# Cross-attention stage: reordering of the ScalarE, VectorE and TensorE work within a head slot, with matching changes to the piece order and the semaphore count formulas

A Trainium2 kernel in raw Bass, reviewed for correctness before it was run.

## The reference

~~~python
import numpy as np
import jax
import jax.numpy as jnp
def _softmax(x, axis=-1):
    return jax.nn.softmax(x, axis=axis)
def _gelu(x):
    return jax.nn.gelu(x, approximate=True)
def _silu(x):
    return jax.nn.silu(x)
def _sigmoid(x):
    return jax.nn.sigmoid(x)
def _layernorm(x, axis=-1, eps=1e-05):
    m = jnp.mean(x, axis=axis, keepdims=True)
    v = jnp.var(x, axis=axis, keepdims=True)
    return (x - m) / jnp.sqrt(v + eps)
def _scatter_add(tgt, idx, src, axis=0):
    return tgt.at[idx].add(src)
def _segment_sum(src, seg, n):
    return jax.ops.segment_sum(src, seg, n)
kernel_name = 'mk_pixart_seq_d1_seqx_r2_af0890'
def setup_inputs(seed: int=0):
    np.random.seed(seed)
    _w = jnp.asarray
    def _rec_inputs():
        import jax
        import jax.numpy as jnp
        _rk = jax.random.key(seed)
        x = -0.0002928 + 1 * jax.random.normal(jax.random.fold_in(_rk, 1), (16, 100, 512), jnp.float32)
        _lenS = 100 - jax.random.randint(jax.random.fold_in(_rk, 7), (16,), 0, max(1, 100 // 4) + 1, jnp.int32)
        _lenS2 = 722 - jax.random.randint(jax.random.fold_in(_rk, 8), (16,), 0, max(1, 722 // 4) + 1, jnp.int32)
        cond_1024 = 0.0061147 + 1.02565 * jax.random.normal(jax.random.fold_in(_rk, 11), (16, 512), jnp.float32)
        _ctx_1024P = jax.random.normal(jax.random.fold_in(_rk, 12), (16, 16, 512), jnp.float32)
        _ctx_1024c = jax.random.dirichlet(jax.random.fold_in(_rk, 512), 0.3 * jnp.ones((16,), jnp.float32), (16, 722))
        _ctx_1024t = jnp.einsum('bsk,bkd->bsd', _ctx_1024c, _ctx_1024P)
        _ctx_1024t = _ctx_1024t * jax.lax.rsqrt(jnp.mean(jnp.square(_ctx_1024t)) + 1e-12) * 0.953939
        ctx_1024 = -0.00265004 + 0.998804 * (_ctx_1024t + 0.3 * jax.random.normal(jax.random.fold_in(_rk, 612), (16, 722, 512), jnp.float32))
        return (x, cond_1024, ctx_1024)
    x, cond_1024, ctx_1024 = _rec_inputs()
    def _L0_xcond_setup():
        import jax, jax.numpy as jnp
        import numpy as np
        LN_EPS = 1e-06
        def _ln(x):
            mu = jnp.mean(x, axis=-1, keepdims=True)
            var = jnp.var(x, axis=-1, keepdims=True)
            return (x - mu) * jax.lax.rsqrt(var + LN_EPS)
        key = jax.random.key(seed)
        H, NH = (512, 16)
        B, N, S = (4, 512, 77)
        MLP = int(H * 4.0)
        ks = jax.random.split(key, 20)
        s = 1.0 / np.sqrt(H)
        return {'x': jax.random.normal(ks[0], (B, N, H), jnp.float32), 'c': jax.random.normal(ks[1], (B, H), jnp.float32), 'context': jax.random.normal(ks[2], (B, S, H), jnp.float32), 'W_mod': jax.random.normal(ks[3], (H, 6 * H), jnp.float32) * s, 'b_mod': jnp.zeros((6 * H,), jnp.float32), 'W_qkv': jax.random.normal(ks[4], (H, 3 * H), jnp.float32) * s, 'b_qkv': jnp.zeros((3 * H,), jnp.float32), 'W_proj': jax.random.normal(ks[5], (H, H), jnp.float32) * s, 'b_proj': jnp.zeros((H,), jnp.float32), 'W_qc': jax.random.normal(ks[6], (H, H), jnp.float32) * s, 'b_qc': jnp.zeros((H,), jnp.float32), 'W_kvc': jax.random.normal(ks[7], (H, 2 * H), jnp.float32) * s, 'b_kvc': jnp.zeros((2 * H,), jnp.float32), 'W_cproj': jax.random.normal(ks[8], (H, H), jnp.float32) * s, 'b_cproj': jnp.zeros((H,), jnp.float32), 'W_mlp1': jax.random.normal(ks[9], (H, MLP), jnp.float32) * s, 'b_mlp1': jnp.zeros((MLP,), jnp.float32), 'W_mlp2': jax.random.normal(ks[10], (MLP, H), jnp.float32) * (1.0 / np.sqrt(MLP)), 'b_mlp2': jnp.zeros((H,), jnp.float32)}
    _L0_xcond_all = _L0_xcond_setup()
    _L0_xcond_in = {k: v for k, v in _L0_xcond_all.items() if k in ('W_mod', 'b_mod', 'W_qkv', 'b_qkv', 'W_proj', 'b_proj', 'W_qc', 'b_qc', 'W_kvc', 'b_kvc', 'W_cproj', 'b_cproj', 'W_mlp1', 'b_mlp1', 'W_mlp2', 'b_mlp2')}
    del _L0_xcond_all
    return {'x': x, 'cond_1024': cond_1024, 'ctx_1024': ctx_1024, 'L0_xcond_W_mod': _L0_xcond_in['W_mod'], 'L0_xcond_b_mod': _L0_xcond_in['b_mod'], 'L0_xcond_W_qkv': _L0_xcond_in['W_qkv'], 'L0_xcond_b_qkv': _L0_xcond_in['b_qkv'], 'L0_xcond_W_proj': _L0_xcond_in['W_proj'], 'L0_xcond_b_proj': _L0_xcond_in['b_proj'], 'L0_xcond_W_qc': _L0_xcond_in['W_qc'], 'L0_xcond_b_qc': _L0_xcond_in['b_qc'], 'L0_xcond_W_kvc': _L0_xcond_in['W_kvc'], 'L0_xcond_b_kvc': _L0_xcond_in['b_kvc'], 'L0_xcond_W_cproj': _L0_xcond_in['W_cproj'], 'L0_xcond_b_cproj': _L0_xcond_in['b_cproj'], 'L0_xcond_W_mlp1': _L0_xcond_in['W_mlp1'], 'L0_xcond_b_mlp1': _L0_xcond_in['b_mlp1'], 'L0_xcond_W_mlp2': _L0_xcond_in['W_mlp2'], 'L0_xcond_b_mlp2': _L0_xcond_in['b_mlp2']}
def reference(x, cond_1024, ctx_1024, L0_xcond_W_mod, L0_xcond_b_mod, L0_xcond_W_qkv, L0_xcond_b_qkv, L0_xcond_W_proj, L0_xcond_b_proj, L0_xcond_W_qc, L0_xcond_b_qc, L0_xcond_W_kvc, L0_xcond_b_kvc, L0_xcond_W_cproj, L0_xcond_b_cproj, L0_xcond_W_mlp1, L0_xcond_b_mlp1, L0_xcond_W_mlp2, L0_xcond_b_mlp2):
    import jax
    import jax.numpy as jnp
    def _L0_xcond_ref(x, c, context, W_mod, b_mod, W_qkv, b_qkv, W_proj, b_proj, W_qc, b_qc, W_kvc, b_kvc, W_cproj, b_cproj, W_mlp1, b_mlp1, W_mlp2, b_mlp2):
        import jax, jax.numpy as jnp
        import numpy as np
        LN_EPS = 1e-06
        def _ln(x):
            mu = jnp.mean(x, axis=-1, keepdims=True)
            var = jnp.var(x, axis=-1, keepdims=True)
            return (x - mu) * jax.lax.rsqrt(var + LN_EPS)
        B, N, H = x.shape
        NH = 16
        hd = H // NH
        scale = hd ** (-0.5)
        c_proj = jax.nn.silu(c) @ W_mod + b_mod
        shift_a, scale_a, gate_a, shift_m, scale_m, gate_m = jnp.split(c_proj, 6, axis=-1)
        def modulate(t, shift, sc):
            return t * (1 + sc[:, None]) + shift[:, None]
        x_norm = modulate(_ln(x), shift_a, scale_a)
        qkv = x_norm @ W_qkv + b_qkv
        q, k, v = jnp.split(qkv, 3, axis=-1)
        q = q.reshape(B, N, NH, hd).transpose(0, 2, 1, 3)
        k = k.reshape(B, N, NH, hd).transpose(0, 2, 1, 3)
        v = v.reshape(B, N, NH, hd).transpose(0, 2, 1, 3)
        attn_w = jax.nn.softmax(jnp.einsum('bhqd,bhkd->bhqk', q, k) * scale, axis=-1)
        attn_out = jnp.einsum('bhqk,bhkd->bhqd', attn_w, v)
        attn_out = attn_out.transpose(0, 2, 1, 3).reshape(B, N, H)
        attn_out = attn_out @ W_proj + b_proj
        x = x + gate_a[:, None] * attn_out
        S = context.shape[1]
        q_c = _ln(x) @ W_qc + b_qc
        kv_c = _ln(context) @ W_kvc + b_kvc
        k_c, v_c = jnp.split(kv_c, 2, axis=-1)
        q_c = q_c.reshape(B, N, NH, hd).transpose(0, 2, 1, 3)
        k_c = k_c.reshape(B, S, NH, hd).transpose(0, 2, 1, 3)
        v_c = v_c.reshape(B, S, NH, hd).transpose(0, 2, 1, 3)
        c_attn_w = jax.nn.softmax(jnp.einsum('bhqd,bhsd->bhqs', q_c, k_c) * scale, axis=-1)
        c_attn_out = jnp.einsum('bhqs,bhsd->bhqd', c_attn_w, v_c)
        c_attn_out = c_attn_out.transpose(0, 2, 1, 3).reshape(B, N, H)
        c_attn_out = c_attn_out @ W_cproj + b_cproj
        x = x + c_attn_out
        x_norm2 = modulate(_ln(x), shift_m, scale_m)
        h = jax.nn.gelu(x_norm2 @ W_mlp1 + b_mlp1)
        h = h @ W_mlp2 + b_mlp2
        x = x + gate_m[:, None] * h
        return x
    x = _L0_xcond_ref(x, cond_1024, ctx_1024, L0_xcond_W_mod, L0_xcond_b_mod, L0_xcond_W_qkv, L0_xcond_b_qkv, L0_xcond_W_proj, L0_xcond_b_proj, L0_xcond_W_qc, L0_xcond_b_qc, L0_xcond_W_kvc, L0_xcond_b_kvc, L0_xcond_W_cproj, L0_xcond_b_cproj, L0_xcond_W_mlp1, L0_xcond_b_mlp1, L0_xcond_W_mlp2, L0_xcond_b_mlp2)
    return x
_drawn_inputs = setup_inputs
def setup_inputs(seed=0):
    import zlib
    import numpy as np
    out = dict(_drawn_inputs(seed))
    spreads = {'L0_xcond_b_mod': (0.0, 0.1),
     'L0_xcond_b_qkv': (0.0, 0.1),
     'L0_xcond_b_proj': (0.0, 0.1),
     'L0_xcond_b_qc': (0.0, 0.572),
     'L0_xcond_b_kvc': (0.0, 0.1),
     'L0_xcond_b_cproj': (0.0, 0.1),
     'L0_xcond_b_mlp1': (0.0, 0.1),
     'L0_xcond_b_mlp2': (0.0, 0.1)}
    factors = {}
    for name, (base, spread) in spreads.items():
        noise = np.random.default_rng([zlib.crc32(name.encode()), seed]).standard_normal(out[name].shape)
        drawn = base * np.exp(spread * noise) if base else spread * noise
        out[name] = jnp.asarray(drawn.astype(out[name].dtype))
    for name, factor in factors.items():
        out[name] = (out[name] * factor).astype(out[name].dtype)
    return out
~~~

## The kernel before

This version passed the check below.

Parts that the change does not touch are left out, as marked.

~~~python
from contextlib import ExitStack
import concourse.bass as bass
from concourse import mybir
F32 = mybir.dt.float32
F32R = mybir.dt.float32r
I32 = mybir.dt.int32
ALU = mybir.AluOpType
ACT = mybir.ActivationFunctionType
AX = mybir.AxisListType
P = 128
B, N, D = 16, 100, 512
S = 722
NH, HD = 16, 32
MLP = 4 * D
FC = D // P
MC = MLP // P
GROUP_BATCHES = 4
GROUPS = B // GROUP_BATCHES
GT = GROUP_BATCHES * N
SCALE = float(HD) ** -0.5
LN_EPS = 1e-6
RSQRT_SEED = 0x5F3759DF
NEWTON_ROUNDS = 3
SEED_STEPS = 3
NEWTON_STEPS = 1 + 4 * NEWTON_ROUNDS
BIAS_OF = {}
# ... lines 27 to 31 left out
BIAS_COLS = _at
# ... lines 33 to 62 left out
class Shared:
    def __init__(self, nc, ctx):
        def sb(name, shape, dt=F32):
            return ctx.enter_context(nc.sbuf_tensor(name, shape, dt))
# ... lines 67 to 74 left out
        self.consts = ctx.enter_context(nc.semaphore("consts"))
        self.kv_landed = [ctx.enter_context(nc.semaphore(f"kv_landed{i}")) for i in range(2)]
# ... lines 77 to 79 left out
def self_attention_stage(nc, sh, dram):
    GJ = GROUP_BATCHES
    UNITS = 2 * GJ
    chunks = [("mod", 0), ("mod", 1), ("qkv", 0), ("qkv", 1), ("qkv", 2), ("mod", 2), ("proj", 0), ("qc", 0)]
    with ExitStack() as ctx:
        def sb(name, shape, dt=F32):
            return ctx.enter_context(nc.sbuf_tensor(name, shape, dt))
        def sem(name):
            return ctx.enter_context(nc.semaphore(name))
        bank = ctx.enter_context(nc.psum_tensor("bank1", [P, 8, 512], F32))
# ... lines 90 to 171 left out
        def _(pe):
# ... lines 173 to 188 left out
            with pe.Fori(0, GROUPS) as g:
# ... lines 190 to 227 left out
                def turn_probs(u):
                    pe.wait_ge(exp_done, UNITS * g + u + 1)
                    if u == 0:
                        pe.wait_ge(xm_ready, GJ * g + GJ)
                    else:
                        pe.wait_ge(p_copied, UNITS * g + u)
                    for h in range(8):
# ... lines 235 to 255 left out
                for u in range(UNITS):
# ... lines 257 to 260 left out
                    turn_probs(u)
                    if u >= 3 and u % 2:
                        turn_att((u - 3) // 2)
                weigh(UNITS - 1)
# ... lines 265 to 279 left out
                for j in range(GJ):
                    pe.wait_ge(ln_b, GJ * g + j + 1)
                    if j < 2:
                        pe.wait_ge(p_copied, UNITS * g + UNITS)
                    else:
                        pe.wait_ge(xn_lo, GJ * g + j - 1)
                    for f in range(FC):
# ... lines 287 to 296 left out
        def _(act):
# ... lines 298 to 306 left out
            with act.Fori(0, GROUPS) as g:
# ... lines 308 to 322 left out
                def copy_probs(u):
                    act.wait_ge(p_turned, UNITS * g + u + 1)
                    act.wait_ge(pv_mm, UNITS * g + (u - 1 if u >= 2 else 0))
                    act.activation(prob_t[u % 2][:], bank[0:N, 4:6, 0:4 * N], ACT.Copy).then_inc(p_copied, 1)
                for u in range(UNITS):
# ... lines 328 to 332 left out
                for f in range(FC):
                    act.wait_ge(proj_mm, FC * g + f + 1)
                    act.wait_ge(x1_ready, FC * g + (f - 1 if f >= 2 else 0))
                    for j in range(GJ):
                        last = act.activation(gated[f % 2][:, j * N:(j + 1) * N], bank[:, f, j * N:(j + 1) * N],
# ... lines 338 to 343 left out
                for f in range(FC):
                    act.wait_ge(q_mm, FC * g + f + 1)
                    act.wait_ge(q_split, 2 * FC * g + (2 * f - 2 if f >= 2 else 0))
                    act.activation(q32[f % 2][:], bank[:, f, 0:GT], ACT.Identity, bias=sh.b_qc_scaled[:, f:f + 1],
                                   scale=SCALE).then_inc(q32_done, 1)
        @block.vector
        def _(dve):
# ... lines 351 to 353 left out
            for k, (kind, q) in enumerate(chunks):
                if kind == "mod":
# ... lines 356 to 359 left out
                    m += 1
                else:
                    dve.wait_ge(w_hi_done, w + 1)
                    sl = slice(q * 512, (q + 1) * 512)
# ... lines 364 to 371 left out
            with dve.Fori(0, GROUPS) as g:
# ... lines 373 to 396 left out
                def soften(u):
# ... lines 398 to 400 left out
                    dve.wait_ge(top_done, UNITS * g + u + 1)
                    dve.wait_ge(p_turned, UNITS * g + (u - 1 if u >= 2 else 0))
                    dve.tensor_tensor(prob[u % 2][:].rearrange("p (b h) k -> p b h k", b=2), s,
                                      top[:, u % 2, :].rearrange("p (b h) -> p b h", b=2).unsqueeze(3).to_broadcast([N, 2, 4, N]),
                                      ALU.subtract).then_inc(sub_done, 1)
                def normalise(u):
                    o = bank[0:N, 6, 0:8 * (HD + 1)].rearrange("p (h d) -> p h d", h=8)
                    heads = att[(u // 2) % 2][:].rearrange("p (f q r d) -> p q r f d", f=4, q=2, r=2)[:, u % 2]
# ... lines 409 to 411 left out
                    dve.wait_ge(recip_done, UNITS * g + u + 1)
                    dve.wait_ge(att_turned, GJ * g + (j - 1 if j >= 2 else 0))
                    dve.tensor_tensor(heads, o[:, :, 0:HD].rearrange("p (r f) d -> p r f d", r=2),
                                      recip[:, u % 2, :].rearrange("p (r f) -> p r f", r=2).unsqueeze(3).to_broadcast([N, 2, 4, HD]),
# ... lines 416 to 427 left out
                for u in range(UNITS):
                    soften(u)
                    if u >= 2:
                        normalise(u - 2)
                    if u >= 4 and u % 2 == 0:
                        split_att((u - 4) // 2)
                normalise(UNITS - 2)
                split_att(GJ - 2)
                normalise(UNITS - 1)
                split_att(GJ - 1)
                for f in range(FC):
# ... lines 439 to 471 left out
            pool.memset(v[:, :, :, HD:HD + 1], 1.0).then_inc(ones_set, 1)
            pool.wait_ge(sh.consts, 48)
            pool.wait_ge(mod_one, 1)
            pool.wait_ge(gate_bias, 2)
            with pool.Fori(0, GROUPS) as g:
                pool.wait_ge(ln_a, GJ * g)
                pool.dma_start(x_tok[:], dram["x_tok"][:, bass.ds(g * GJ, GJ), :]).then_inc(x_landed, 16)
                wait_apart(pool, sh.consts, gated_done, FC * g)
                pool.tensor_copy(gp[:, 0:12, :], sh.mod[:, 0:12, bass.ds(g * GJ, GJ)]).then_inc(gp_ready, 1)
                pool.tensor_copy(gp[:, 12:16, :], sh.gate_bias[:, 0:4, bass.ds(g * GJ, GJ)]).then_inc(gp_ready, 1)
                wait_apart(pool, sh.consts, seed_a, SEED_STEPS * g + SEED_STEPS)
                newton_rsqrt(pool, sh.consts, newton_a, NEWTON_STEPS * g, mean_var[:], var_eps[:], rstd[:], newton_work[:], neg_mean[:])
                wait_apart(pool, sh.consts, seed_b, SEED_STEPS * g + SEED_STEPS)
                newton_rsqrt(pool, sh.consts, newton_b, NEWTON_STEPS * g, mean_var[:], var_eps[:], rstd[:], newton_work[:], neg_mean[:])
def cross_attention_stage(nc, sh, dram):
    TILES = [(t * P, min(P, S - t * P)) for t in range((S + P - 1) // P)]
    CT = len(TILES)
    HALF = S // 2
    WIDE = HALF + 1
    V_UNITS = [(t, c) for t in range(CT) for c in range(FC)]
    V_SLOTS = [4, 5, 6, 7, 12, 13, 14, 15]
    V_SHARE = len(V_UNITS) // len(V_SLOTS)
    SLOTS = {0: ["K2a"], 1: ["K2b"], 2: ["K3a"], 3: ["K3b", "T0"], 8: ["T5", "K0a"], 9: ["K0b"], 10: ["K1a"], 11: ["K1b"]}
    for _i, _s in enumerate(V_SLOTS):
        SLOTS[_s] = [f"T{_s - 3}"] if _s < 8 else []
        SLOTS[_s] += [f"V{t}{c}" for t, c in V_UNITS[_i * V_SHARE:(_i + 1) * V_SHARE]]
    ENDS = {s: [x[:2] if x[0] == "V" else x for x in work if x[0] != "V" or int(x[2]) == FC - 1]
            for s, work in SLOTS.items()}
    ORDER = [x for s in range(NH) for x in ENDS[s]]
    LATE = 4
    SPLIT = [x for x in ORDER if x[0] != "V"]
    VS = [x for x in ORDER if x[0] == "V"]
    BIG = [x for x in ORDER if x[0] != "T"]
    def pieces_done(b, x):
        return len(ORDER) * (b + 1) - LATE + ORDER.index(x) + 1
    def splits_done(b, x):
        return len(SPLIT) * (b + 1) - LATE + SPLIT.index(x) + 1
    def vs_done(b, x):
        return len(VS) * (b + 1) + VS.index(x) + 1
    with ExitStack() as ctx:
        def sb(name, shape, dt=F32):
            return ctx.enter_context(nc.sbuf_tensor(name, shape, dt))
        def sem(name):
            return ctx.enter_context(nc.semaphore(name))
        bank = ctx.enter_context(nc.psum_tensor("bank2", [P, 8, 512], F32))
        PROBS_T, PIECES, OUT, TURNED = 2, 4, 6, 7
        wkv_hi = sb("wkv_hi", [P, FC, 2 * D], F32R)
        wkv_lo = sb("wkv_lo", [P, FC, 2 * D], F32R)
        c_raw = sb("c_raw", [P, CT, D])
        c_norm = sb("c_norm", [P, CT, D])
        c_hi = sb("c_hi", [P, FC, S], F32R)
        c_lo = sb("c_lo", [P, FC, S], F32R)
        stats = sb("stats2", [P, CT, 6])
        mean_var = sb("mean_var2", [P, CT, 2])
        var_eps = sb("var_eps2", [P, CT])
        half_bits = sb("half_bits2", [P, CT], I32)
        rstd = sb("rstd2", [P, CT])
        newton_work = sb("newton_work2", [P, CT])
        neg_mean = sb("neg_mean2", [P, CT])
        k_hi = sb("k_hi", [P, 2, S], F32R)
        k_lo = sb("k_lo", [P, 2, S], F32R)
        k_stack = sb("k_stack", [3 * HD, NH, S + 1], F32R)
        q_stack = sb("q_stack", [3 * HD, NH, N], F32R)
        v_next = sb("v_next", [P, CT, D])
        v_now = sb("v_now", [P, CT, D])
        neg_top = sb("neg_top", [N, NH])
        total = sb("total", [N, NH])
        recip = sb("recip2", [N, NH])
        prob = [sb(f"prob2_{i}", [N, S]) for i in range(2)]
        prob_t = [sb(f"prob_t2_{i}", [P, CT, N]) for i in range(4)]
        out_t = sb("out_t", [P, FC, N])
        att = sb("att2", [N, D])
        w_hi_done, w_lo_done, cleared = sem("w_hi_done2"), sem("w_lo_done2"), sem("cleared")
        ctx_landed = [sem(f"ctx_landed{t}") for t in range(CT)]
        k_landed = [sem(f"k_landed{f}") for f in range(FC)]
        q_landed = [sem(f"q_landed{i}") for i in range(2)]
# ... lines 548 to 550 left out
        piece_mm, hi_done, lo_done, v_copied = (sem(n) for n in ("piece_mm", "hi_done", "lo_done", "v_copied2"))
        v_moved = [sem(f"v_moved{i}") for i in range(2)]
        s_mm, top_done, exp_done, p_turned, p_copied_dve, p_copied_act, pv_mm = (
            sem(n) for n in ("s_mm2", "top_done2", "exp_done2", "p_turned2", "p_copied_dve", "p_copied_act", "pv_mm2"))
        recip_done, out_taken, out_turned, att_ready = (
            sem(n) for n in ("recip_done2", "out_taken", "out_turned", "att_ready2"))
        mod_landed = [sem(f"mod_landed{i}") for i in range(2)]
        mod_mm, mod_added = sem("mod_mm2"), sem("mod_added2")
        def steps(eng, step, modulation=None):
            step(-1)
            if modulation:
                modulation()
            step(0)
            with eng.Fori(1, B - 2) as b:
                step(b)
            step(B - 2, last_ln=True)
            step(B - 1, last_ln=True, last=True)
        def own(b, last, x):
            if x in ORDER[:LATE]:
                return not is_first(b)
            return not last
        def is_first(b):
            return isinstance(b, int) and b < 0
        def is_int(b, n):
            return isinstance(b, int) and b == n
        def piece_bank(x):
            return TURNED if x[0] == "T" else PIECES + BIG.index(x) % 2
        block = ctx.enter_context(nc.Block())
        @block.sync
        def _(sp):
            def load_ctx(m, t):
                at, n = TILES[t]
                sp.dma_start(c_raw[0:n, t, :], dram["ctx"][bass.ds(m, 1), at:at + n, :].rearrange("b s d -> (b s) d")
                             ).then_inc(ctx_landed[t], 16)
            def load_q(b, half):
                hs = slice(8 * half, 8 * half + 8)
                for i, name in enumerate(("q_hi", "q_hi", "q_lo")):
                    sp.dma_start(q_stack[i * HD:(i + 1) * HD, hs, :].bitcast(F32),
                                 dram[name].rearrange("(h d) t -> d h t", d=HD)[:, hs, bass.ds(b * N, N)]
                                 ).then_inc(q_landed[half], 16)
# ... lines 591 to 596 left out
            def step(b, last_ln=False, last=False):
                first = is_first(b)
                if not first:
                    sp.wait_ge(s_mm, NH * b)
                    load_q(b, 1)
                if not last_ln:
                    for t in range(CT):
                        sp.wait_ge(ctx_normed, CT * (b + 2))
                        load_ctx(b + 2, t)
                if not first:
                    wait_apart(sp, sh.consts, lo_done, splits_done(b, "K2b"))
                    if not is_int(b, 0):
                        sp.wait_ge(s_mm, NH * b - 4)
                    stack_k(2)
                    sp.wait_ge(lo_done, splits_done(b, "K3b"))
                    stack_k(3)
                    if not is_int(b, 0):
                        sp.wait_ge(att_ready, b)
                        sp.dma_start(dram["att"][:, bass.ds(b - 1, 1), :].rearrange("p b d -> p (b d)"), att[:]
# ... lines 616 to 623 left out
            def load_modulation():
# ... lines 625 to 627 left out
                sp.dma_start(sh.raw[:, 1], dram["w_cproj"]).then_inc(mod_landed[1], 16)
            for t in range(CT):
                load_ctx(0, t)
            for q in range(2):
                sp.wait_ge(w_lo_done, q + 1)
                sp.dma_start(sh.raw[:, q], dram["w_mod"][:, :, (3 + q) * 512:(4 + q) * 512]).then_inc(mod_landed[q], 16)
            steps(sp, step, load_modulation)
            sp.wait_ge(att_ready, B)
            sp.dma_start(dram["att"][:, B - 1, :], att[:]).then_inc(att_stored, 16)
            sp.wait_ge(att_stored, 16 * B)
            sp.wait_ge(mod_landed[1], 32)
        @block.tensor
        def _(pe):
            pe.wait_ge(w_lo_done, 2)
            pe.wait_ge(cleared, 3)
            def bank_freed(b, x):
                if x[0] == "T":
                    if x != "T0":
                        pe.wait_ge(lo_done, splits_done(b, f"T{int(x[1]) - 1}"))
                    elif not is_first(b) and not is_int(b, 0):
                        pe.wait_ge(att_ready, b)
                    return
                at = BIG.index(x)
                if is_first(b) and at < LATE + 2:
                    return
                before, its_step = BIG[at - 2], (b if at >= 2 else b - 1)
                if before[0] == "V":
                    pe.wait_ge(v_copied, vs_done(its_step, before))
                else:
                    pe.wait_ge(lo_done, splits_done(its_step, before))
            def piece(b, x):
                if x[0] == "T":
                    t = int(x[1])
                    n = TILES[t][1]
                    bank_freed(b, x)
                    pe.wait_ge(ctx_normed, CT * (b + 1) + t + 1)
                    for c in range(FC):
                        mm = pe.transpose(bank[:, TURNED, c * P:c * P + n], c_norm[0:n, t, c * P:(c + 1) * P], sh.ident[0:n, 0:n])
                elif x[0] == "V":
                    t, c = int(x[1]), int(x[2])
                    at_t, n = TILES[t]
                    out = bank[0:n, piece_bank(x[:2]), :]
# ... lines 670 to 675 left out
                    if c < FC - 1:
                        return
                else:
                    f, half = int(x[1]), "ab".index(x[2])
                    at_k = half * (S - WIDE)
                    bank_freed(b, x)
# ... lines 682 to 687 left out
            def scores(b, h):
                if h % 8 == 0:
                    pe.wait_ge(q_landed[h // 8], 48 * (b + 1))
                if h % 4 == 0:
                    pe.wait_ge(k_landed[h // 4], 192 * (b + 1))
                if not (is_int(b, 0) and h == 0):
                    pe.wait_ge(exp_done, NH * b + h)
                for half in range(2):
# ... lines 696 to 698 left out
            def turn_probs(n, h):
                pe.wait_ge(exp_done, n + 1)
                if not is_int(n, 0):
                    pe.wait_ge(p_copied_dve, n)
                    pe.wait_ge(p_copied_act, n)
                for t, (at, rows) in enumerate(TILES):
                    mm = pe.transpose(bank[0:rows, PROBS_T + t // 3, (t % 3) * N:(t % 3 + 1) * N],
                                      prob[h % 2][:, at:at + rows], sh.ident[0:N, 0:N])
                mm.then_inc(p_turned, 1)
            def weigh(b, g):
                pe.wait_ge(p_copied_dve, NH * b + 4 * g + 4)
                pe.wait_ge(p_copied_act, NH * b + 4 * g + 4)
                if g % 2 == 0:
                    pe.wait_ge(v_moved[g // 2], b + 1)
                if g == 0 and not is_int(b, 0):
                    pe.wait_ge(out_taken, b)
                for t, (at, rows) in enumerate(TILES):
                    for j in range(4):
                        h = 4 * g + j
                        mm = pe.matmul(bank[j * HD:(j + 1) * HD, OUT, g * N:(g + 1) * N], v_now[0:rows, t, h * HD:(h + 1) * HD],
                                       prob_t[j][0:rows, t, :], start=(t == 0), stop=(t == CT - 1), tile_position=(0, j * HD))
                mm.then_inc(pv_mm, 1)
            def turn_out(b, t5_step):
                pe.wait_ge(out_taken, b + 1)
                pe.wait_ge(lo_done, splits_done(t5_step, "T5"))
                for f in range(FC):
                    mm = pe.transpose(bank[0:N, TURNED, f * P:(f + 1) * P], out_t[:, f, :], sh.ident)
                mm.then_inc(out_turned, 1)
            def step(b, last_ln=False, last=False):
                for s in range(NH):
                    if not is_first(b):
                        scores(b, s)
                        if s >= 1:
                            turn_probs(NH * b + s - 1, s - 1)
                        elif not is_int(b, 0):
                            turn_probs(NH * b - 1, NH - 1)
                    for x in SLOTS[s]:
                        if own(b, last, x):
                            piece(b, x)
                    if is_first(b):
                        continue
                    if s % 4 == 0 and s > 0:
                        weigh(b, s // 4 - 1)
                    elif s == 0 and not is_int(b, 0):
                        weigh(b - 1, 3)
                    if s == 2 and not is_int(b, 0):
                        turn_out(b - 1, b - 1)
            def modulation():
                for m in range(3):
                    pe.wait_ge(mod_landed[m % 2], 16 * (m // 2 + 1))
                    if m == 2:
                        pe.wait_ge(mod_added, 1)
                    for f in range(4):
                        for c in range(FC):
                            mm = pe.matmul(bank[:, OUT + m % 2, f * B:(f + 1) * B], sh.raw[:, m % 2, c, f * P:(f + 1) * P],
                                           sh.silu[:, c, :], start=(c == 0), stop=(c == FC - 1))
                    mm.then_inc(mod_mm, 1)
                pe.wait_ge(mod_added, 3)
            steps(pe, step, modulation)
            turn_probs(NH * B - 1, NH - 1)
            weigh(B - 1, 3)
            turn_out(B - 1, B - 2)
        @block.scalar
        def _(act):
            for q in range(2):
                act.wait_ge(sh.kv_landed[q], 16)
                act.activation(wkv_hi[:, :, q * 512:(q + 1) * 512], sh.raw[:, q], ACT.Copy).then_inc(w_hi_done, 1)
            def take(b, x):
                src = bank[:, piece_bank(x), :]
                act.wait_ge(piece_mm, pieces_done(b, x))
                if x[0] == "T":
                    at, n = TILES[int(x[1])]
                    act.activation(c_hi[:, :, at:at + n], src.rearrange("p (c s) -> p c s", c=FC)[:, :, 0:n],
                                   ACT.Copy).then_inc(hi_done, 1)
                elif x[0] == "V":
                    n = TILES[int(x[1])][1]
                    if x == "V0":
                        act.wait_ge(v_moved[1], b + 1)
                        act.wait_ge(v_moved[0], b + 1)
                    act.activation(v_next[0:n, int(x[1]), :], src[0:n, :], ACT.Copy).then_inc(v_copied, 1)
                else:
                    f, half = int(x[1]), "ab".index(x[2])
                    if half == 0 and not (is_first(b)) and f < 2:
                        act.wait_ge(k_landed[f + 2], 192 * (b + 1))
                    if half == 0 and f >= 2:
                        act.wait_ge(k_landed[f - 2], 192 * (b + 1))
                    act.activation(k_hi[:, f % 2, half * HALF:(half + 1) * HALF], src[:, half:half + HALF],
                                   ACT.Identity, bias=sh.b("kc", f)).then_inc(hi_done, 1)
            def soften(b, h):
                act.wait_ge(top_done, NH * b + h + 1)
                if not (is_int(b, 0) and h < 2):
                    act.wait_ge(p_turned, NH * b + h - 1)
                if h % 8 == 0 and not is_int(b, 0):
                    act.wait_ge(recip_done, 2 * b - 1 + h // 8)
                act.activation(prob[h % 2][:].rearrange("p (a k) -> p a k", a=2), bank[0:N, 0:2, 1:1 + HALF], ACT.Exp,
                               bias=neg_top[:, h:h + 1], accum_out=total[:, h:h + 1]).then_inc(exp_done, 1)
            def copy_probs(b, h):
                act.wait_ge(p_turned, NH * b + h + 1)
                if not (is_int(b, 0) and h < 4):
                    act.wait_ge(pv_mm, 4 * b + h // 4)
                act.activation(prob_t[h % 4][:, 3:6, :], bank[:, PROBS_T + 1, 0:3 * N].rearrange("p (t q) -> p t q", t=3),
                               ACT.Copy).then_inc(p_copied_act, 1)
            def step(b, last_ln=False, last=False):
                for s in range(NH):
                    if not is_first(b):
                        if s >= 1:
                            copy_probs(b, s - 1)
                        elif not is_int(b, 0):
                            copy_probs(b - 1, NH - 1)
                        soften(b, s)
                    for x in ENDS[s]:
                        if own(b, last, x):
                            take(b, x)
            act.wait_ge(cleared, 3)
            steps(act, step)
            copy_probs(B - 1, NH - 1)
        @block.vector
        def _(dve):
            for q in range(2):
                sl = slice(q * 512, (q + 1) * 512)
                dve.wait_ge(w_hi_done, q + 1)
                dve.tensor_tensor(wkv_lo[:, :, sl], sh.raw[:, q], wkv_hi[:, :, sl].bitcast(F32), ALU.subtract).then_inc(w_lo_done, 1)
            dve.memset(bank[:, PROBS_T + 1, :], 0.0).then_inc(cleared, 1)
            def ln_stats(m, t):
                n = TILES[t][1]
                dve.wait_ge(ctx_landed[t], 16 * (m + 1))
                dve.bn_stats(stats[0:n, t, :], c_raw[0:n, t, :]).then_inc(st_done, 1)
            def ln_seed(m):
                dve.wait_ge(st_done, CT * (m + 1))
                if not is_int(m, 0):
                    wait_apart(dve, sh.consts, ctx_normed, CT * m)
                for t in range(CT):
                    n = TILES[t][1]
                    dve.bn_aggr(mean_var[0:n, t, :], stats[0:n, t, :]).then_inc(mv_done, 1)
                dve.wait_ge(mv_done, CT * (m + 1))
                seed_rsqrt(dve, seed_done, SEED_STEPS * m, mean_var[:], var_eps[:], half_bits[:], rstd[:])
            def take(b, x):
                if x[0] == "V":
                    return
                src = bank[:, piece_bank(x), :]
                dve.wait_ge(hi_done, splits_done(b, x))
                if x[0] == "T":
                    at, n = TILES[int(x[1])]
                    dve.tensor_tensor(c_lo[:, :, at:at + n], src.rearrange("p (c s) -> p c s", c=FC)[:, :, 0:n],
                                      c_hi[:, :, at:at + n].bitcast(F32), ALU.subtract).then_inc(lo_done, 1)
                else:
                    f, half = int(x[1]), "ab".index(x[2])
                    sl = slice(half * HALF, (half + 1) * HALF)
                    dve.scalar_tensor_tensor(out=k_lo[:, f % 2, sl], in0=src[:, half:half + HALF], scalar=sh.b("kc", f),
# ... lines 848 to 852 left out
            def copy_probs(b, h):
                dve.wait_ge(p_turned, NH * b + h + 1)
                if not (is_int(b, 0) and h < 4):
                    dve.wait_ge(pv_mm, 4 * b + h // 4)
                dve.tensor_copy(prob_t[h % 4][:, 0:3, :], bank[:, PROBS_T, 0:3 * N].rearrange("p (t q) -> p t q", t=3)
                                ).then_inc(p_copied_dve, 1)
            def invert_totals(b, half):
                hs = slice(8 * half, 8 * half + 8)
                dve.wait_ge(exp_done, NH * b + 8 * half + 8)
                dve.reciprocal(recip[:, hs], total[:, hs]).then_inc(recip_done, 1)
            def take_out(b):
                dve.wait_ge(pv_mm, 4 * b + 4)
                dve.tensor_copy(out_t[:], bank[:, OUT, 0:FC * N].rearrange("p (f t) -> p f t", f=FC)).then_inc(out_taken, 1)
            def normalise(b):
                dve.wait_ge(out_turned, b + 1)
                dve.wait_ge(recip_done, 2 * b + 2)
                if not is_int(b, 0):
                    dve.wait_ge(att_stored, 16 * b)
                dve.tensor_tensor(att[:].rearrange("p (h d) -> p h d", h=NH),
                                  bank[0:N, TURNED, :].rearrange("p (h d) -> p h d", h=NH),
                                  recip[:].unsqueeze(2).to_broadcast([N, NH, HD]), ALU.mult).then_inc(att_ready, 1)
            def step(b, last_ln=False, last=False):
                for s in range(NH):
                    if not is_first(b):
                        top(b, s)
                        if s >= 1:
                            copy_probs(b, s - 1)
                        elif not is_int(b, 0):
                            copy_probs(b - 1, NH - 1)
                        if s == 1 and not is_int(b, 0):
                            invert_totals(b - 1, 1)
                            take_out(b - 1)
                        if s == 3 and not is_int(b, 0):
                            normalise(b - 1)
                        if s == 9:
                            invert_totals(b, 0)
                    for x in ENDS[s]:
                        if own(b, last, x):
                            take(b, x)
                    if not last_ln:
                        if 6 <= s < 12:
                            ln_stats(b + 2, s - 6)
                        if s == 12:
                            ln_seed(b + 2)
            dve.wait_ge(cleared, 3)
            for t in range(CT):
                ln_stats(0, t)
            ln_seed(0)
            def modulation():
                for m in range(3):
                    dve.wait_ge(mod_mm, m + 1)
                    dve.tensor_tensor(sh.mod[:, 12 + 4 * m:16 + 4 * m, :],
                                      bank[:, OUT + m % 2, 0:4 * B].rearrange("p (f b) -> p f b", f=4),
                                      sh.bias[:, 12 + 4 * m:16 + 4 * m].unsqueeze(2).to_broadcast([P, 4, B]),
                                      ALU.add).then_inc(mod_added, 1)
                dve.wait_ge(mod_added, 3)
                dve.tensor_scalar(sh.mod[:, 16:20, :], sh.mod[:, 16:20, :], 1.0, None, ALU.add)
                dve.tensor_tensor(sh.gate_bias[:, 4:8, :], sh.mod[:, 20:24, :],
                                  sh.bias[:, BIAS_OF["mlp2"]].unsqueeze(2).to_broadcast([P, 4, B]), ALU.mult)
            steps(dve, step, modulation)
            copy_probs(B - 1, NH - 1)
            invert_totals(B - 1, 1)
            take_out(B - 1)
            normalise(B - 1)
        @block.gpsimd
        def _(pool):
            pool.memset(k_stack[:, :, 0:1].bitcast(F32), 0.0)
            pool.memset(mean_var[:, CT - 1, :], 1.0).then_inc(cleared, 1)
            pool.memset(v_next[:, CT - 1, :], 0.0).then_inc(cleared, 1)
            def normalise_ctx(m):
                wait_apart(pool, sh.consts, seed_done, SEED_STEPS * (m + 1))
                newton_rsqrt(pool, sh.consts, newton_done, NEWTON_STEPS * m, mean_var[:], var_eps[:], rstd[:],
                             newton_work[:], neg_mean[:])
                pool.wait_ge(newton_done, NEWTON_STEPS * (m + 1))
                for t, (at, n) in enumerate(TILES):
                    if not is_int(m, 0):
                        wait_apart(pool, sh.consts, piece_mm, pieces_done(m - 2, f"T{t}"))
                    pool.tensor_scalar(c_norm[0:n, t, :], c_raw[0:n, t, :], neg_mean[0:n, t:t + 1], rstd[0:n, t:t + 1],
                                       ALU.add, ALU.mult).then_inc(ctx_normed, 1)
            def move_v(b, half):
                pool.wait_ge(v_copied, CT * (b + 1))
                if not is_int(b, 0):
                    wait_apart(pool, sh.consts, pv_mm, 4 * (b - 1) + 2 * half + 2)
                pool.tensor_copy(v_now[:, :, 256 * half:256 * half + 256], v_next[:, :, 256 * half:256 * half + 256]
                                 ).then_inc(v_moved[half], 1)
            def step(b, last_ln=False, last=False):
                if not is_first(b):
                    move_v(b, 1)
                if not last_ln:
# ... lines 942 to 946 left out
def mlp_stage(nc, sh, dram):
    GJ = GROUP_BATCHES
    HB = 2
    with ExitStack() as ctx:
        def sb(name, shape, dt=F32):
            return ctx.enter_context(nc.sbuf_tensor(name, shape, dt))
        def sem(name):
            return ctx.enter_context(nc.semaphore(name))
        bank = ctx.enter_context(nc.psum_tensor("bank3", [P, 8, 512], F32))
# ... lines 956 to 1075 left out
        def _(act):
# ... lines 1077 to 1092 left out
            with act.Fori(0, GROUPS) as g:
                for c in range(MC):
                    act.wait_ge(h_mm, MC * g + c + 1)
                    if c >= HB:
                        act.wait_ge(h_split, 2 * MC * g + 2 * (c - HB) + 2)
                    elif c == 0:
                        act.wait_ge(h_split, 2 * MC * g)
                    act.activation(xm[:, c % HB, :], bank[:, 4 + c % 4, 0:GT], ACT.Gelu_apprx_tanh,
# ... lines 1101 to 1103 left out
                for f in range(FC):
                    act.wait_ge(y_ready, FC * g + (f - 1 if f >= 2 else 0))
                    for j in range(GJ):
                        last = act.activation(xm[:, 2 + f % 2, j * N:(j + 1) * N], bank[:, f, j * N:(j + 1) * N],
# ... lines 1108 to 1110 left out
        def _(dve):
# ... lines 1112 to 1157 left out
            with dve.Fori(0, GROUPS) as g:
                for c in range(MC):
                    dve.wait_ge(gelu_done, MC * g + c + 1)
                    if c >= HB:
                        dve.wait_ge(y_mm, MC * g + c - HB + 1)
                    elif c == 0:
                        dve.wait_ge(y_mm, MC * g)
                    dve.tensor_copy(h_hi[c % HB][:], xm[:, c % HB, :]).then_inc(h_split, 1)
# ... lines 1166 to 1183 left out
def build(nc, x_tok, x_t, ctx_tok, cond_t, bias_cols, ident, w_mod, w_qkv, w_proj, w_qc, w_kvc, w_cproj, w_mlp1, w_mlp2, out):
# ... lines 1185 to 1187 left out
    dram["x1"] = nc.dram_tensor("scratch_x1", (P, FC, B * N), F32, kind="Internal").ap()
    dram["q_hi"] = nc.dram_tensor("scratch_q_hi", (D, B * N), F32, kind="Internal").ap()
    dram["q_lo"] = nc.dram_tensor("scratch_q_lo", (D, B * N), F32, kind="Internal").ap()
    dram["att"] = nc.dram_tensor("scratch_att", (N, B, D), F32, kind="Internal").ap()
    for name in ("x2", "xm_hi", "xm_lo"):
        dram[name] = nc.dram_tensor("scratch_" + name, (P, FC, B * N), F32, kind="Internal").ap()
# ... lines 1194 to 1198 left out
_INS = ["x_tok", "x_t", "ctx_tok", "cond_t", "bias_cols", "ident", "w_mod", "w_qkv", "w_proj", "w_qc", "w_kvc",
        "w_cproj", "w_mlp1", "w_mlp2"]
def kernel(x, cond_1024, ctx_1024, L0_xcond_W_mod, L0_xcond_b_mod, L0_xcond_W_qkv, L0_xcond_b_qkv,
# ... lines 1202 to 1226 left out
    for name in _INS:
        a = laid[name]
        arrays[f"in_{name}_dram"] = a
        args.append(nc.dram_tensor(f"in_{name}_dram", a.shape, _mybir.dt.from_np(a.dtype), kind="ExternalInput").ap())
    args.append(nc.dram_tensor("out_0_dram", (P, FC, B * N), _mybir.dt.float32, kind="ExternalOutput").ap())
# ... lines 1232 to 1236 left out
~~~

## The change

The change lets ScalarE and VectorE drain a large PSUM piece (K or V) one slot after TensorE produced it, so that copying probabilities and the softmax do not queue behind matmuls just issued. Small context transposes (T pieces) are still drained in their own slot. T0 moves ahead of K3b so that all engines handle pieces in one order, and the counts now come from a common `done` function with an explicit `OWN` list. The output transpose, its normalisation and the layer-norm statistics also move to slots where they should wait less.

~~~diff
--- before.py
+++ after.py
@@ -486,27 +486,33 @@
 def cross_attention_stage(nc, sh, dram):
     TILES = [(t * P, min(P, S - t * P)) for t in range((S + P - 1) // P)]
     CT = len(TILES)
     HALF = S // 2
+    LN_SLOT = 7
     WIDE = HALF + 1
     V_UNITS = [(t, c) for t in range(CT) for c in range(FC)]
     V_SLOTS = [4, 5, 6, 7, 12, 13, 14, 15]
     V_SHARE = len(V_UNITS) // len(V_SLOTS)
-    SLOTS = {0: ["K2a"], 1: ["K2b"], 2: ["K3a"], 3: ["K3b", "T0"], 8: ["T5", "K0a"], 9: ["K0b"], 10: ["K1a"], 11: ["K1b"]}
+    SLOTS = {0: ["K2a"], 1: ["K2b"], 2: ["K3a"], 3: ["T0", "K3b"], 8: ["T5", "K0a"], 9: ["K0b"], 10: ["K1a"], 11: ["K1b"]}
     for _i, _s in enumerate(V_SLOTS):
         SLOTS[_s] = [f"T{_s - 3}"] if _s < 8 else []
         SLOTS[_s] += [f"V{t}{c}" for t, c in V_UNITS[_i * V_SHARE:(_i + 1) * V_SHARE]]
     ENDS = {s: [x[:2] if x[0] == "V" else x for x in work if x[0] != "V" or int(x[2]) == FC - 1]
             for s, work in SLOTS.items()}
     ORDER = [x for s in range(NH) for x in ENDS[s]]
-    LATE = 4
+    OWN = ["K2a", "K2b", "K3a", "K3b"]
     SPLIT = [x for x in ORDER if x[0] != "V"]
     VS = [x for x in ORDER if x[0] == "V"]
     BIG = [x for x in ORDER if x[0] != "T"]
+    def done(seq, b, x):
+        at = seq.index(x)
+        if isinstance(b, int) and b < 0:
+            return len([y for y in seq[:at + 1] if y not in OWN])
+        return len(seq) * (b + 1) - len(OWN) + at + 1
     def pieces_done(b, x):
-        return len(ORDER) * (b + 1) - LATE + ORDER.index(x) + 1
+        return done(ORDER, b, x)
     def splits_done(b, x):
-        return len(SPLIT) * (b + 1) - LATE + SPLIT.index(x) + 1
+        return done(SPLIT, b, x)
     def vs_done(b, x):
         return len(VS) * (b + 1) + VS.index(x) + 1
     with ExitStack() as ctx:
         def sb(name, shape, dt=F32):
@@ -565,11 +571,17 @@
                 step(b)
             step(B - 2, last_ln=True)
             step(B - 1, last_ln=True, last=True)
         def own(b, last, x):
-            if x in ORDER[:LATE]:
+            if x in OWN:
                 return not is_first(b)
             return not last
+        def big_before(b, s, last):
+            if s > 0:
+                return [(b, x) for x in ENDS[s - 1] if x[0] != "T" and own(b, last, x)]
+            return [] if is_first(b) else [(b - 1, x) for x in ENDS[NH - 1]]
+        def turned_now(b, s, last):
+            return [x for x in ENDS[s] if x[0] == "T" and own(b, last, x)]
         def is_first(b):
             return isinstance(b, int) and b < 0
         def is_int(b, n):
             return isinstance(b, int) and b == n
@@ -647,9 +659,9 @@
                     elif not is_first(b) and not is_int(b, 0):
                         pe.wait_ge(att_ready, b)
                     return
                 at = BIG.index(x)
-                if is_first(b) and at < LATE + 2:
+                if is_first(b) and at < len(OWN) + 2:
                     return
                 before, its_step = BIG[at - 2], (b if at >= 2 else b - 1)
                 if before[0] == "V":
                     pe.wait_ge(v_copied, vs_done(its_step, before))
@@ -731,8 +743,10 @@
                         if s >= 1:
                             turn_probs(NH * b + s - 1, s - 1)
                         elif not is_int(b, 0):
                             turn_probs(NH * b - 1, NH - 1)
+                        if s == 2 and not is_int(b, 0):
+                            turn_out(b - 1, b - 1)
                     for x in SLOTS[s]:
                         if own(b, last, x):
                             piece(b, x)
                     if is_first(b):
@@ -740,10 +754,8 @@
                     if s % 4 == 0 and s > 0:
                         weigh(b, s // 4 - 1)
                     elif s == 0 and not is_int(b, 0):
                         weigh(b - 1, 3)
-                    if s == 2 and not is_int(b, 0):
-                        turn_out(b - 1, b - 1)
             def modulation():
                 for m in range(3):
                     pe.wait_ge(mod_landed[m % 2], 16 * (m // 2 + 1))
                     if m == 2:
@@ -799,17 +811,19 @@
                 act.activation(prob_t[h % 4][:, 3:6, :], bank[:, PROBS_T + 1, 0:3 * N].rearrange("p (t q) -> p t q", t=3),
                                ACT.Copy).then_inc(p_copied_act, 1)
             def step(b, last_ln=False, last=False):
                 for s in range(NH):
+                    for its_step, x in big_before(b, s, last):
+                        take(its_step, x)
                     if not is_first(b):
                         if s >= 1:
                             copy_probs(b, s - 1)
                         elif not is_int(b, 0):
                             copy_probs(b - 1, NH - 1)
+                    for x in turned_now(b, s, last):
+                        take(b, x)
+                    if not is_first(b):
                         soften(b, s)
-                    for x in ENDS[s]:
-                        if own(b, last, x):
-                            take(b, x)
             act.wait_ge(cleared, 3)
             steps(act, step)
             copy_probs(B - 1, NH - 1)
         @block.vector
@@ -872,28 +886,32 @@
                                   bank[0:N, TURNED, :].rearrange("p (h d) -> p h d", h=NH),
                                   recip[:].unsqueeze(2).to_broadcast([N, NH, HD]), ALU.mult).then_inc(att_ready, 1)
             def step(b, last_ln=False, last=False):
                 for s in range(NH):
+                    again = not is_first(b) and not is_int(b, 0)
                     if not is_first(b):
                         top(b, s)
+                    if s == 1 and again:
+                        take_out(b - 1)
+                    for its_step, x in big_before(b, s, last):
+                        take(its_step, x)
+                    if not is_first(b):
                         if s >= 1:
                             copy_probs(b, s - 1)
-                        elif not is_int(b, 0):
+                        elif again:
                             copy_probs(b - 1, NH - 1)
-                        if s == 1 and not is_int(b, 0):
-                            invert_totals(b - 1, 1)
-                            take_out(b - 1)
-                        if s == 3 and not is_int(b, 0):
-                            normalise(b - 1)
-                        if s == 9:
-                            invert_totals(b, 0)
-                    for x in ENDS[s]:
-                        if own(b, last, x):
-                            take(b, x)
+                    if s == 1 and again:
+                        invert_totals(b - 1, 1)
+                    if s == 2 and again:
+                        normalise(b - 1)
+                    for x in turned_now(b, s, last):
+                        take(b, x)
+                    if s == 9 and not is_first(b):
+                        invert_totals(b, 0)
                     if not last_ln:
-                        if 6 <= s < 12:
-                            ln_stats(b + 2, s - 6)
-                        if s == 12:
+                        if LN_SLOT <= s < LN_SLOT + CT:
+                            ln_stats(b + 2, s - LN_SLOT)
+                        if s == LN_SLOT + CT:
                             ln_seed(b + 2)
             dve.wait_ge(cleared, 3)
             for t in range(CT):
                 ln_stats(0, t)
~~~

## The check

The check is the build for the chip, then a run in the instruction-level simulator with its race detector on. The run must end, and the outputs must be finite and agree with the reference within bounds. The ways it can end:

A. it passes
B. a data race: two accesses to the same memory (SBUF, PSUM or DRAM) that nothing orders, a PSUM bank conflict among them
C. a semaphore race: a wait that different increments can meet, or an increment or clear that is not ordered with a wait and can change what the wait sees
D. deadlock or hang: instructions wait on each other for ever, whether the build finds the cycle, the simulator stops, or the run times out
E. NaN or inf turns up in an output or on the way
F. wrong values: finite, but they differ from the reference by more than the check allows
G. a read of memory that was never written or still holds another tile's data, or an access out of bounds
H. the build refuses the kernel: no space, an operand or instruction that the hardware rules do not allow, or a check of the builder such as low-precision accumulation
I. the chip stops the program with an error

## The review, before the run

**Drain order against ORDER.** ScalarE and VectorE now take the previous slot's big pieces and then this slot's T pieces. The resulting sequence is K2a K2b K3a T0 K3b T1 T2 V0 T3 V1 T4 V2 T5 K0a K0b K1a K1b V3 V4 V5. It equals the new `ORDER` (20 items), and its non-V part equals `SPLIT` (14 items). In a full step `hi_done` and `lo_done` therefore rise in the order the formulas assume.

**Counts, first step.** `done` for b = -1 counts only pieces outside `OWN`: 16 in `ORDER`, 10 in `SPLIT`. Step 0 then starts from 20 - 4 = 16 and 14 - 4 = 10, which is consistent. V5 of step -1 is taken in slot 0 of step 0 with count 16, which is right.

**Counts, middle steps.** Each full step adds 20 and 14. The formula `len(seq) * (b + 1) - len(OWN) + at + 1` agrees with that.

**Counts, last step (b = 15, `last=True`).** `own` returns `not last` for anything outside `OWN`, so T0 is not issued and TensorE runs only K2a, K2b, K3a and K3b.
- Before this step `piece_mm` stands at 16 + 15·20 = 316. The four pieces bring it to 317, 318, 319 and 320.
- `ORDER.index("K3b")` is now 4, because T0 precedes it. `pieces_done(15, "K3b")` is 20·16 - 4 + 4 + 1 = 321.
- ScalarE reaches that take in slot 4 through `big_before(15, 4, True)` and runs `act.wait_ge(piece_mm, pieces_done(b, x))` for 321. No increment to 321 exists.

The `SPLIT` counts have the same gap. They stand at 10 + 15·14 = 220 before the step and can reach at most 224, while `splits_done(15, "K3b")` is 224 - 4 + 4 + 1 = 225. VectorE's wait on `hi_done` and the sync engine's `sp.wait_ge(lo_done, splits_done(b, "K3b"))` ask for that 225.

With ScalarE stopped before `copy_probs(15, 3)`, TensorE's `weigh(15, 0)` waits for `p_copied_act` at 244 and also stops. In the old order K3b had index 3, so the wait was 320 and was met. `done` special-cases only b < 0, and nothing visible covers the step that skips T0.

**Could something fail earlier?**
- c_hi and c_lo: T0 writes columns 0–127 while K3b reads 360–721, so they are disjoint. ScalarE takes K3a before T0, so K3a's reads have ended. T2 (256–383) follows the K3b take. Safe.
- Piece banks 4 and 5: `bank_freed` waits on the piece two back. Those takes now come one slot later but still before TensorE needs them (V3 in ScalarE slot 14 before V50; V5 in slot 0 before K2b). No cycle.
- TURNED bank: `turn_out` waits on T5's `lo_done`, T0 waits on `att_ready`, and `normalise` in slot 2 waits on `out_turned`. Safe.
- OUT bank and `out_t`: `take_out` waits on `pv_mm` 4b, and `weigh(b, 0)` waits on `out_taken`. Safe.
- `total` and `recip`: `soften` waits on `recip_done` at h = 0 and 8. The order of the two `invert_totals` calls is unchanged. Safe.
- v_next and v_now: V0 waits on both `v_moved` semaphores. `move_v` waits on all six V copies, including the delayed V5. Safe.
- Layer norm: slots 7–12 plus the seed in slot 13 fit in 16 slots. The waits are unchanged.
- Modulation: V5 left pending sits in bank 5, while modulation uses banks 6 and 7. Safe.
- Shapes, dtypes and arithmetic do not change.

The place that deserves the least trust is the meeting of `SLOTS[3] = ["T0", "K3b"]`, `own(..., last=True)` and `done`.

Chances: A 2%, B 2%, C 2%, D 91%, E 0.5%, F 1%, G 0.5%, H 0.5%, I 0.5%.
Forecast: D

## The result

The version deadlocked.

~~~text
DeadlockException: Deadlock detected!
simulate(): machine quiescent with 7 timeline(s) still parked — deadlock:
  core 0 I-1847: parked on SemWait { wait: SyncWait { sync_type: semaphore, id: 179, ant_name: Some("lo_done"), wait_mode: sem_ge_imm, wait_value: Some(225), wait_reg: None }, receive_overhead_ns: 0 }
  core 0 I-3912: parked on SemWait { wait: SyncWait { sync_type: semaphore, id: 187, ant_name: Some("p_copied_dve"), wait_mode: sem_ge_imm, wait_value: Some(244), wait_reg: None }, receive_overhead_ns: 12 }
  core 0 I-4774: parked on SemWait { wait: SyncWait { sync_type: semaphore, id: 177, ant_name: Some("piece_mm"), wait_mode: sem_ge_imm, wait_value: Some(321), wait_reg: None }, receive_overhead_ns: 8 }
  core 0 I-4776: parked on DeviceAcquire { device: Engine { engine: Activation, component: WAIT_STAGE }, role: OTHER, parts: DeviceParts { mask: 65535, mode: 0 } }
  core 0 I-5483: parked on SemWait { wait: SyncWait { sync_type: semaphore, id: 178, ant_name: Some("hi_done"), wait_mode: sem_ge_imm, wait_value: Some(225), wait_reg: None }, receive_overhead_ns: 7 }
  core 0 I-5485: parked on DeviceAcquire { device: Engine { engine: DVE, component: WAIT_STAGE }, role: OTHER, parts: DeviceParts { mask: 65535, mode: 0 } }
  core 0 I-5933: parked on SemWait { wait: SyncWait { sync_type: semaphore, id: 96, ant_name: Some("barrier_Pool_Activation_PE_DVE_SP_gather"), wait_mode: sem_ge_imm, wait_value: Some(4), wait_reg: None }, receive_overhead_ns: 8 }
  The program has branches, so an instruction said to be still to come may never run.
  Core 0: ACT is stuck at I-4774 (Activation, kernel.py:797): piece_mm (Sem177) is 320 and must be >= 321. Everything found on this core that adds to it has run; PE I-3896 (Matmult, kernel.py:61) is the last in program order.
  Core 0: SP is stuck at I-1847 (DMACopy, kernel.py:607): lo_done (Sem179) is 223 and must be >= 225. DVE I-5483 (TensorScalarPtr, kernel.py:861) would add 1, but DVE is stuck at it.
  Core 0: DVE is stuck at I-5483 (TensorScalarPtr, kernel.py:861): hi_done (Sem178) is 223 and must be >= 225. ACT I-4774 (Activation, kernel.py:797) would add 1, but ACT is stuck at it.
  Core 0: PL is stuck at I-5933 (EventSemaphore, just after kernel.py:954): barrier_Pool_Activation_PE_DVE_SP_gather (Sem96) is 0 and must be >= 4. SP I-5930 (Drain, just after kernel.py:648) would add 1, but comes 16 instructions after I-1847, where SP is stuck; 7 more instructions would add to it.
[cut]
~~~

## The repair

A later version passed the same check. Against the failing version:

~~~diff
--- before.py
+++ after.py
@@ -501,18 +501,20 @@
     ORDER = [x for s in range(NH) for x in ENDS[s]]
     OWN = ["K2a", "K2b", "K3a", "K3b"]
     SPLIT = [x for x in ORDER if x[0] != "V"]
     VS = [x for x in ORDER if x[0] == "V"]
     BIG = [x for x in ORDER if x[0] != "T"]
     def done(seq, b, x):
         at = seq.index(x)
         if isinstance(b, int) and b < 0:
             return len([y for y in seq[:at + 1] if y not in OWN])
+        if isinstance(b, int) and b == B - 1:
+            return len(seq) * B - len(OWN) + len([y for y in seq[:at + 1] if y in OWN])
         return len(seq) * (b + 1) - len(OWN) + at + 1
     def pieces_done(b, x):
         return done(ORDER, b, x)
     def splits_done(b, x):
         return done(SPLIT, b, x)
     def vs_done(b, x):
         return len(VS) * (b + 1) + VS.index(x) + 1
     with ExitStack() as ctx:
         def sb(name, shape, dt=F32):
~~~

## Why

The fault is the meeting of three lines. `SLOTS` now has `3: ["T0", "K3b"]`, `own` ends with `return not last` for every piece outside `OWN`, and `done` counts a position with `len(seq) * (b + 1) - len(OWN) + at + 1`. That formula assumes that every piece listed before `x` has been issued in the same step. In `step(B - 1, last_ln=True, last=True)` this no longer holds, because T0 stands before K3b in the list but is not issued.

The counts in `piece_mm` are these. The first step adds 16, and the 15 full steps 0 to 14 add 20 each, which makes 316. Step 15 issues K2a, K2b, K3a and K3b, so the semaphore ends at 320. `pieces_done(15, "K3b")` is 20·16 - 4 + 4 + 1 = 321. The tool reports exactly this: "piece_mm (Sem177) is 320 and must be >= 321", and says that everything found that adds to it has run.

`hi_done` and `lo_done` have the same gap. They stand at 10 + 15·14 = 220 before step 15 and at 223 after K2a, K2b and K3a. `splits_done(15, "K3b")` is 14·16 - 4 + 4 + 1 = 225. K3b's own increment could only bring each to 224, so the waits of VectorE and of the sync engine are out of reach in themselves. They do not fail only because ScalarE stopped.

The order in code is as follows.
- **TensorE** issues K3b in slot 3 and has already done so.
- **ScalarE and VectorE** each take K3b in slot 4, through `big_before`, ahead of `copy_probs(15, 3)`. Both stop at that take.
- **TensorE** in slot 4 reaches `weigh(15, 0)`, whose first wait is `pe.wait_ge(p_copied_dve, NH * b + 4 * g + 4)`, that is 244. Copies up to head 2 of step 15 give 243, and the next one lies behind VectorE's stop.
- **The sync engine** stops at `sp.wait_ge(lo_done, splits_done(b, "K3b"))`.
- **GpSimd** is parked at a barrier that the stopped engines never reach.

There is no circular wait at the root. The root is a set of thresholds one above anything the program can produce.

In the old order K3b had index 3, so the same formula gave 320 and 224, and both were met. The four own pieces then formed a prefix of the list, which is why one formula covered the last step too.

The repair adds two lines to `done`. For `b == B - 1` the count becomes `len(seq) * B - len(OWN)` plus the number of `OWN` pieces up to `x`. For K3b this is 320 - 4 + 4 = 320 and 224 - 4 + 4 = 224. The values for K2a, K2b and K3a are as before. This is a cure and not a silenced check: each wait still names the increment that K3b itself makes, since K3b is the last of the four. The other lines printed in that diff are unchanged context.

The repaired version keeps the delayed drains, the new place of `turn_out` and `normalise`, and `LN_SLOT`, and it passed. Those parts therefore did not cause the deadlock. Moving K3b back ahead of T0 in the list alone would restore index 3, but it does not fit the delayed drains: they take T0 in slot 3 and K3b in slot 4, so in a full step T0's increments of `hi_done` and `lo_done` would come at the count that stands for K3b. That alternative was not run. The evidence does not show whether the reordering made the kernel faster.

## On a chip

Yes: by the code's own counts `piece_mm` ends at 320 and nothing in the program can raise it to 321, so ScalarE would wait for ever and the run would end in a timeout. The Trainium skill's page "Debugging Trainium Hangs" lists unsatisfiable semaphore waits among the causes of kernel hangs; no run on a chip is shown.

## The review in hindsight

The forecast was right, and the numbers 321, 320 and 225 came out as the tool printed them. What decided it was counting the last step apart from the middle ones: "`done` special-cases only b < 0, and nothing visible covers the step that skips T0." The review first confirmed that the drain order equals `ORDER` in a full step. It then asked which of the listed pieces `own` really issues when `last=True`.

One detail is off. The review says that TensorE's `weigh(15, 0)` "waits for `p_copied_act` at 244". The first wait in `weigh` is on `p_copied_dve`, and the tool shows TensorE parked there. VectorE stops at its own K3b take ahead of `copy_probs(15, 3)`, so that count is short as well. The review had named VectorE's wait for 225 but did not carry it on to TensorE's first wait. The letter does not depend on this.

## What to carry to other kernels

Where wait values come from a position in a list of work, recompute them for every step that skips some of the list, the first and the last above all. Moving an item that a step skips ahead of one that the same step does changes the later item's position without changing the number of increments in that step. Compare the highest value each semaphore can reach with the highest value any engine waits for. A match in the middle steps says nothing about the ends.
